# A change to a kernel

A Trainium2 kernel in raw Bass. Each change is traced through the code before it is run; then its result is given, and at the end why.

## The inputs

From the reference program:

~~~python
kernel_name = 'mk_metaformer_d2_conv_nchw128_r2_895375'
~~~

The reference program's inputs, by name, type and shape:

~~~text
x: float32 [8, 64, 112, 112]
L0_conv_wq: float32 [32, 64]
L0_conv_wk: float32 [32, 64]
L0_conv_wv: float32 [32, 64]
L0_conv_wo: float32 [64, 32]
L0_conv_bn_gamma: float32 [64]
L0_conv_bn_beta: float32 [64]
L0_conv_bn_mean: float32 [64]
L0_conv_bn_var: float32 [64]
L0_ffn_router_w: float32 [64, 8]
L0_ffn_router_b: float32 [8]
L0_ffn_expert_w: float32 [8, 64, 64]
L0_ffn_expert_b: float32 [8, 64]
L1_conv_pos: float32 [1, 64, 8, 8]
L1_conv_W_in: float32 [64, 256]
L1_conv_conv_w: float32 [128, 4]
L1_conv_conv_b: float32 [128]
L1_conv_W_xproj: float32 [128, 36]
L1_conv_W_dt: float32 [4, 128]
L1_conv_b_dt: float32 [128]
L1_conv_A_log: float32 [128, 16]
L1_conv_Dp: float32 [128]
L1_conv_W_out: float32 [128, 64]
L1_ffn_gate_w: float32 [32, 64]
L1_ffn_gate_b: float32 [32]
L1_ffn_weight1: float32 [32, 65, 256]
L1_ffn_weight2: float32 [32, 257, 64]
~~~

## The kernel

This version passes the check below. Parts that the changes do not touch are left out, as marked.

~~~python
from contextlib import ExitStack
import concourse.bass as bass
from concourse import mybir
F32 = mybir.dt.float32
BF16 = mybir.dt.bfloat16
U32 = mybir.dt.uint32
ALU = mybir.AluOpType
ACT = mybir.ActivationFunctionType
AX = mybir.AxisListType
P = 128
C = 64
WIN = 7
WT = WIN * WIN
WP = 64
NE = 8
WS = 8
ST = WS * WS
CONV = 4
NS = 16
RK = 4
DI = 128
EC = 32
HID = 256
TOPK = 8
BANK = 512
SLOTS = 2
RESET = 1.0e15
BIG = 1.0e30
# ... lines 29 to 35 stand in the diff
def banks(n):
    return [(a, min(a + BANK, n)) for a in range(0, n, BANK)]
def program(nc, x, wq, wk, wv, wo, gamma, beta, mean, var, router_w, router_b, expert_w, expert_b,
            pos, w_in, conv_w, conv_b, w_xproj, w_dt, b_dt, a_log, d_skip, w_out,
            gate_w, gate_b, weight1, weight2, out, x2, x3, logits, tokens):
    B, _, H, W = x.shape
    HW = H * W
    NP = B // 2
    TA = WIN * W
    NWA = W // WIN
    SA = H // WIN
    TB = WS * W
    NWB = W // WS
    SB = H // WS
    NCH = TB // P
    ROWS = WIN
    GB = NE * ROWS * 2
    def pairs(t):
        return t.rearrange("(k i) c h w -> k (i c) (h w)", i=2)
    x_v, out_v = pairs(x), pairs(out)
    with ExitStack() as top:
        def sbuf(name, shape, dt=F32, on=top):
            return on.enter_context(nc.sbuf_tensor(name, shape, dt))
        def psum(name, shape, dt=F32, on=top):
            return on.enter_context(nc.psum_tensor(name, shape, dt))
        phase_sems = []
        def new_sem(name, turn=0):
            handle = nc.alloc_semaphore(name=name)
            phase_sems.append(handle)
            if turn:
                nc.sync.sem_inc(handle, turn)
            return handle
        def end_phase():
            nc.clear_and_free_semaphores(phase_sems)
            phase_sems.clear()
            nc.all_engine_barrier()
        def new_sems(name, n=SLOTS, turn=0):
            return [new_sem(f"{name}{i}", turn) for i in range(n)]
        ident = sbuf("ident", [P, P])
# ... lines 75 to 90 stand in the diff
        conv_bias = sbuf("conv_bias", [P, 1])
        wx = sbuf("wx", [P, RK + 2 * NS])
        wx4 = sbuf("wx4", [RK, P])
        wdt = sbuf("wdt", [RK, DI])
        w_dt_full = sbuf("w_dt_full", [P, DI])
        dt_bias = sbuf("dt_bias", [P, 1])
        decay = sbuf("decay", [P, 4, 4])
        spread = sbuf("spread", [P, 4, P])
        w_bc = sbuf("w_bc", [P, 4, 2 * NS])
        rows_bc = sbuf("rows_bc", [P, 8, P], BF16)
        fold = sbuf("fold", [P, 32])
        skip = sbuf("skip", [P, P])
        skip_col = sbuf("skip_col", [P, 1])
        w_out_t = sbuf("w_out_t", [P, C])
        w_gate = sbuf("w_gate", [P, 2 * EC])
        b_gate = sbuf("b_gate", [2 * EC, 1])
# ... lines 107 to 112 stand in the diff
            wk_t = sbuf("wk_t", [C // 2, C], on=st)
            wo_t = sbuf("wo_t", [C // 2, C], on=st)
            bn_row = sbuf("bn_row", [P, 4, C], on=st)
            inv_row = sbuf("inv_row", [P, C], on=st)
            tmp_row = sbuf("tmp_row", [P, C], on=st)
            rest = sbuf("rest", [48, P], on=st)
            rest2 = sbuf("rest2", [48, P], on=st)
            fold4 = sbuf("fold4", [P, 4, 32], on=st)
            w_in_t = sbuf("w_in_t", [P, 2 * DI], on=st)
            taps = sbuf("taps", [P, DI, CONV], on=st)
            pq = psum("pq", [P, BANK], on=st)
            pv = psum("pv", [P, BANK], on=st)
            pd = psum("pd", [P, BANK], on=st)
            zeroed = new_sem("setup_zeroed")
            loaded = new_sem("setup_loaded")
            masks = new_sem("setup_masks")
            acts = new_sem("setup_acts")
            prods = new_sem("setup_prods")
            dves = new_sem("setup_dves")
            loads = []
            for i in range(2):
                c0 = C * i
                loads += [
                    (wq2[:, i, :], wq), (wv2[:, i, :], wv),
                    (w_router[c0:c0 + C, NE * i:NE * i + NE], router_w),
                    (w_exp[c0:c0 + C, :, c0:c0 + C], expert_w.rearrange("e d c -> d e c")),
# ... lines 139 to 143 left out
                for part in range(3):
                    r0 = 16 * part + NE * i
                    loads.append((b_exp[r0:r0 + NE, c0:c0 + C], expert_b))
# ... lines 147 to 152 left out
            loads += [
                (wk_t[:, :], wk), (wo_t[:, :], wo.rearrange("o m -> m o")),
                (b_router[:, :], router_b.partition_broadcast(P)),
# ... lines 156 to 162 left out
            with nc.Block() as block:
# ... lines 164 to 171 left out
                def _(pool):
# ... lines 173 to 181 left out
                    for t in (ident, ident_bf, pick, spread, fold4, average, rows_bc):
# ... lines 183 to 189 left out
                    for part in range(3):
                        mark(pick[:].rearrange("r e (i c) -> r e i c", i=2), [[-1, NE], [-NE, 2], [0, C]], -16 * part)
                    for part in (0, 2, 3):
                        mark(rows_bc[:].rearrange("r m (n j) -> r m n j", j=32), [[-4, 8], [-1, 4], [0, 32]], -32 * part)
                    link(g.iota(rank8[:], pattern=[[-1, NE]], base=NE, channel_multiplier=0,
# ... lines 195 to 212 left out
                def _(dve):
                    v = nc.vector
                    for t in (w_router, w_exp, b_exp, w_gate, w_qk, w_vo, w_z, w_conv):
# ... lines 216 to 229 left out
                    link(v.tensor_tensor(inv_row[:], inv_row[:], bn_row[:, 0, :], ALU.mult))
                    link(v.tensor_tensor(tmp_row[:], inv_row[:], bn_row[:, 2, :], ALU.mult))
                    for c0 in (0, C):
                        link(v.tensor_tensor(shift[:, c0:c0 + C], bn_row[:, 1, :], tmp_row[:], ALU.subtract))
                    for c0 in (0, C):
                        s = slice(c0, c0 + C)
                        link(v.tensor_scalar(w_qk[s, s], pq[s, 0:C], float(C // 2) ** -0.5, None, ALU.mult))
                        link(v.tensor_tensor(w_vo[s, s], pv[s, 0:C], inv_row[s, :], ALU.mult))
                    link(v.tensor_copy(b_exp3[:, 0, :], b_exp[:]))
                    link(v.tensor_tensor(rest[:], b_exp[:], b_exp3[:, 0, :], ALU.subtract))
                    link(v.tensor_copy(b_exp3[:, 1, :], rest[:]))
                    link(v.tensor_tensor(rest2[:], rest[:], b_exp3[:, 1, :], ALU.subtract))
                    link(v.tensor_copy(b_exp3[:, 2, :], rest2[:]))
                    for i in range(2):
                        q = slice(C * i, C * i + C)
                        link(v.tensor_copy(w_z[q, i, :], w_in_t[q, DI:2 * DI]))
                        for k in range(CONV):
                            q = slice(C * ((i + k // 2) % 2), C * ((i + k // 2) % 2) + C)
                            link(v.tensor_tensor(w_conv[q, i, k % 2, :], w_in_t[q, 0:DI], taps[q, :, k], ALU.mult))
                    link(v.tensor_copy(w_dt_full[:], pd[:, 0:DI]))
                    link(v.tensor_scalar(decay[:], decay[:], -1.0, -1e-12, ALU.mult, ALU.min))
                    for part in range(4):
                        link(v.tensor_copy(w_bc[:, part, :], wx[:, RK:RK + 2 * NS]))
                    link(v.tensor_reduce(fold[:], fold4[:].rearrange("p n j -> p j n"), AX.X, ALU.add))
                    link(v.tensor_scalar(skip[:], ident[:], skip_col[:, 0:1], None, ALU.mult))
        def phase_a():
            HALF = SA // SLOTS
            with ExitStack() as st:
# ... lines 258 to 272 left out
                lg = sb("a_lg", [W, 2 * WIN, NE])
                ex = sb("a_ex", [W, 2 * WIN, NE])
                cd = sb("a_cd", [W, 2 * WIN, NE])
                o1 = sb("a_o1", [W, 2 * WIN, NE])
                o2 = sb("a_o2", [W, 2 * WIN, NE])
# ... lines 278 to 282 left out
                def sems(name, turn=1):
                    return new_sems("a_" + name, SLOTS, turn)
                pads_zero = new_sem("a_pads")
                x_loaded, stored = sems("loaded", 16), sems("stored", 16)
                xc_ready, sq_ready, var_ready, ln_ready, rstd_ready = (sems(n) for n in ("xc", "sq", "var", "ln", "rstd"))
                xw_ready = sems("xw", 2)
                t_ready, ts_ready, score_ready, max_ready, sub_ready, exp_ready, sum_ready, rec_ready, prob_ready = (
                    sems(n) for n in ("t", "ts", "score", "max", "sub", "exp", "sum", "rec", "prob"))
                tr_ready, pt_ready, v_ready, vw_ready, o_ready, x1_ready = (
                    sems(n) for n in ("tr", "pt", "v", "vw", "o", "x1"))
                xc2_ready, sq2_ready, var2_ready, ln2_ready, rstd2_ready, xn_ready = (
                    sems(n) for n in ("xc2_", "sq2_", "var2_", "ln2_", "rstd2_", "xn"))
                rout_ready, expl_ready, gtr_ready, gt_ready = (sems(n) for n in ("rout", "expl", "gtr", "gt"))
                small = sems("small", SMALL)
                gate_ready, xg_ready, moe_ready = (sems(n, NE) for n in ("gate", "xg", "moe"))
                acc_ready, res_ready = sems("acc"), sems("res")
# ... lines 299 to 311 left out
                with nc.Block() as block:
# ... lines 313 to 377 left out
                    def _(dve):
                        v = nc.vector
                        shape = [W, 2 * WIN, NE]
                        rank = rank8[0:W, :].unsqueeze(1).broadcast_to(shape)
                        bias = b_router[0:W, :].unsqueeze(1).broadcast_to(shape)
                        def half(s, it, m, im):
# ... lines 384 to 394 left out
                            def experts(lo, hi):
                                for x in range(lo, hi):
                                    dve.wait_ge(gate_ready[m], NE * im + x + 1)
                                    if x >= 2:
                                        dve.wait_ge(moe_ready[m], NE * im + x - 1)
                                    v.tensor_tensor(xg[2 * m + x % 2][:], xn[m][:], pb[m][:, 0:TA], ALU.mult).then_inc(xg_ready[m], 1)
                            if m is not None:
                                dve.wait_ge(rout_ready[m], im + 1)
                                v.tensor_tensor(lg[m][:], pa[m][0:W, 0:2 * WIN * NE].rearrange("p (r e) -> p r e", e=NE), bias,
                                                ALU.add).then_inc(small[m], 1)
# ... lines 405 to 409 left out
                                v.scalar_tensor_tensor(cd[m][:], lg[m][:], 0.0, rank, ALU.is_ge, ALU.mult).then_inc(small[m], 1)
# ... lines 411 to 416 left out
                                v.scalar_tensor_tensor(lg[m][:], o1[m][:], -BIG, lg[m][:], ALU.mult, ALU.add).then_inc(small[m], 1)
# ... lines 418 to 422 left out
                                v.tensor_tensor(cd[m][:], cd[m][:], rank, ALU.mult).then_inc(small[m], 1)
# ... lines 424 to 428 left out
                                v.tensor_tensor(o1[m][:], o1[m][:], o2[m][:], ALU.add).then_inc(small[m], 1)
                                chain(13)
                                v.tensor_tensor(o1[m][:], o1[m][:], ex[m][:], ALU.mult).then_inc(small[m], 1)
                                chain(14)
                                v.tensor_reduce(g1[m][:], o1[m][:], AX.X, ALU.add).then_inc(small[m], 1)
                                chain(15)
                                v.reciprocal(g1[m][:], g1[m][:]).then_inc(small[m], 1)
                            if s is not None:
                                dve.wait_ge(rstd_ready[s], it + 1)
                                for side in range(2):
                                    ws = slice(side * (NWA // 2), (side + 1) * (NWA // 2))
                                    v.tensor_tensor(by_win(xw[s][:, side::2, :]), win(pa[s][:, 0:TA])[:, :, ws], win(sq[s])[:, :, ws],
                                                    ALU.mult).then_inc(xw_ready[s], 1)
                            if m is not None:
                                chain(16)
                                v.tensor_tensor(o1[m][:], o1[m][:], wide, ALU.mult).then_inc(small[m], 1)
# ... lines 445 to 463 left out
                            if s is not None:
                                dve.wait_ge(exp_ready[s], it + 1)
                                v.tensor_reduce(sm[s][:], pr[s][:, :, 0:WT], AX.X, ALU.add).then_inc(sum_ready[s], 1)
# ... lines 467 to 469 left out
                                v.tensor_tensor(pr[s][:, :, 0:WT], pr[s][:, :, 0:WT], row_max, ALU.mult).then_inc(prob_ready[s], 1)
                            if m is not None:
                                experts(3, 4)
                            if s is not None:
                                dve.wait_ge(v_ready[s], it + 1)
                                v.tensor_tensor(vw[s][:], pa[s][:, 0:NWA * WP].rearrange("p (w t) -> p w t", t=P),
                                                shift[:].unsqueeze(1).broadcast_to([P, NWA // 2, P]), ALU.add).then_inc(vw_ready[s], 1)
                            if m is not None:
                                experts(4, 6)
                            if s is not None:
                                dve.wait_ge(o_ready[s], it + 1)
                                v.tensor_tensor(win(x1[s]), by_win(pb[s][:].rearrange("p (w t) -> p w t", t=WP)), win(xt[s]),
                                                ALU.add).then_inc(x1_ready[s], 1)
                            if m is not None:
                                experts(6, 8)
                            if s is not None:
                                dve.wait_ge(rstd2_ready[s], it + 1)
                                v.tensor_tensor(xn[s][:], pa[s][:, 0:TA], sq[s][:], ALU.mult).then_inc(xn_ready[s], 1)
                            if m is not None:
                                dve.wait_ge(acc_ready[m], im + 1)
                                dve.wait_ge(stored[m], 16 * im)
                                v.tensor_tensor(res[m][:], pa[m][:, 0:TA], x1[m][:], ALU.add).then_inc(res_ready[m], 1)
# ... lines 492 to 494 left out
                    def _(pe):
# ... lines 496 to 500 left out
                        def half(s, it, m, im):
                            def spread_gate(x):
                                for a, b in banks(TA):
                                    last = mm(pb[m][:, a:b], pick[:, x, :], gt[m][:, a:b], start=True, stop=True)
                                last.then_inc(gate_ready[m], 1)
                            def experts(lo, hi):
                                for x in range(lo, hi):
                                    pe.wait_ge(xg_ready[m], NE * im + x + 1)
                                    if x < NE - 1:
                                        spread_gate(x + 1)
                                    for a, b in banks(TA):
                                        last = mm(pa[m][:, a:b], w_exp[:, x, :], xg[2 * m + x % 2][:, a:b],
                                                  start=(x == 0), stop=False)
                                    last.then_inc(moe_ready[m], 1)
                            if s is not None:
# ... lines 516 to 521 left out
                                for a, b in banks(NWA * WP):
                                    last = mm(pb[s][:, a:b], w_qk[:], xw[s][:].rearrange("p w t -> p (w t)")[:, a:b],
# ... lines 524 to 544 left out
                            if s is not None:
                                pe.wait_ge(sub_ready[s], it + 1)
                                for w in range(NWA // 2):
                                    last = mm(pa[s][:, w * P:(w + 1) * P], xw[s][:, 2 * w:2 * w + 2, :].rearrange("p w t -> p (w t)"),
                                              w_vo[:], start=True, stop=True)
# ... lines 550 to 581 left out
                            if m is not None:
                                experts(7, 8)
                                for n in range(3):
                                    for a, b in banks(TA):
                                        last = mm(pa[m][:, a:b], b_exp3[:, n, :], gt[m][:, a:b], start=False, stop=(n == 2))
                                last.then_inc(acc_ready[m], 1)
                            if s is not None:
                                pe.wait_ge(xn_ready[s], it + 1)
                                for r in range(WIN):
                                    last = mm(pa[s][0:W, r * 2 * NE:(r + 1) * 2 * NE], xn[s][:, r * W:(r + 1) * W], w_router[:],
# ... lines 592 to 595 left out
        def phase_b():
# ... lines 597 to 624 left out
            with ExitStack() as st:
                def sb(name, shape, dt=F32):
                    return sbuf("b_" + name, shape, dt, st)
                def ring(name, n):
                    return [sb(f"{name}{i}", [P, TB]) for i in range(n)]
                def sem(name, turn=1):
                    return new_sem("b_" + name, turn)
                def sems(name, n=2, turn=1):
                    return [sem(f"{name}{i}", turn) for i in range(n)]
                xt = sb("x", [P, TB])
                xr = sb("xr", [P, TB])
                sq = sb("sq", [P, TB])
                xc = sb("xc", [P, TB])
                seq = [sb(f"seq{i}", [P, NWB, CONV - 1 + ST]) for i in range(2)]
                resets = sb("resets", [P, NWB])
                x3s = sb("x3s", [P, TB])
                sq2 = sb("sq2", [P, TB])
                xl = sb("xl", [P, TB])
                lg = sb("lg", [2 * EC, TB])
                tok = sb("tok", [P, TB])
                gate = ring("gate", 2)
                gate_next = sb("gate_next", [P, TB])
                yz = ring("yz", 2)
                u = ring("u", 2)
                dt = ring("dt", 2)
                dtu = ring("dtu", 2)
                rest = sq
                parts = [sb(f"parts{i}", [P, TB], BF16) for i in range(2)]
                dts = ring("dts", 4)
                dus = ring("dus", 4)
# ... lines 655 to 662 stand in the diff
                pads_zero = sem("pads", 0)
                x_loaded, xr_loaded, x3_stored, lg_stored = (sem(n, 16) for n in ("loaded", "xrl", "x3st", "lgst"))
                tok_stored = sem("tokst", 32)
                shifted = sem("shifted", 32)
                made = sems("made", NW)
                moved = sems("moved", NW)
                sq_ready, rstd_ready, xn_ready = (sem(n) for n in ("sq", "rstd", "xn"))
                seq_ready = sems("seq")
                abs_ready, e_ready, l_ready, dt_ready, dtu_ready, reset_ready = (
# ... lines 672 to 679 stand in the diff
                sq2_ready, rstd2_ready, xl_ready = (sem(n) for n in ("sq2", "rstd2", "xl"))
                nc.all_engine_barrier()
                def win(t):
                    return t[:, 0:TB].rearrange("p (r w c) -> p r w c", r=WS, c=WS)
                def seqs(t):
                    return t[:, 0:TB].rearrange("p (w r c) -> p r w c", r=WS, c=WS)
                tokens_v = tokens.rearrange("(i r p) c -> i p r c", i=2, p=P)
                def used(it, s, n):
                    return it * (TILES // n) + s // n
                def wait_made(eng, core, name, it, kind):
                    w, c = place(core, name, it, kind)
                    eng.wait_ge(made[w], c + 2)
                    return ww[w]
                def wait_moved(eng, core, name, it, kind):
                    w, c = place(core, name, it, kind)
                    eng.wait_ge(moved[w], c + 2)
                def read(core, name, it, kind):
                    return moved[place(core, name, it, kind)[0]]
                def before(i, it, kind):
                    if i:
                        return 0, it, kind
                    return (-1, it, kind) if kind == FIRST else (1, it - 1, MIDDLE)
                def wait_spread(eng, name, t, i, it, kind):
                    if t < (3 if name == "dt" else 1):
# ... lines 704 to 711 left out
                with nc.Block() as block:
# ... lines 713 to 735 left out
                            wait_moved(sp, core, "out", it - (core == 2), kind)
                            sp.dma_start(x3[:, bass.ds(p * TB, TB)], x3s[:]).then_inc(x3_stored, 16)
                        def store_rest(core, it, kind):
                            p = it - 2
                            wait_moved(sp, core, "lgp", it - (core == 2), kind)
                            sp.dma_start(logits[:, bass.ds(p * TB, TB)], lg[:]).then_inc(lg_stored, 16)
                            wait_moved(sp, core, "tok1", it - (core == 2), kind)
                            for i in range(2):
                                sp.dma_start(tokens_v[i, :, bass.ds(p * NCH, NCH), :],
                                             tok[:].rearrange("p (n i c) -> p n i c", i=2, c=C)[:, :, i, :]).then_inc(tok_stored, 16)
                        sp.dma_start(xt[:], x2[:, 0:TB]).then_inc(x_loaded, 16)
                        shift_seq(1)
                        turn(1, FIRST)
                        with sp.Fori(2, N) as it:
                            turn(it, MIDDLE)
                        turn(N, LAST)
                        store(2, N + 1, LAST)
                        store_rest(2, N + 1, LAST)
                        sp.wait_ge(x3_stored, 16 * (N + 1))
                        sp.wait_ge(lg_stored, 16 * (N + 1))
                        sp.wait_ge(tok_stored, 32 * (N + 1))
                    @block.gpsimd
                    def _(pool):
# ... lines 759 to 768 stand in the diff
                            pool.wait_ge(dtu_ready[i], o + 1)
                            first = dt[i][:].rearrange("p (w t) -> p w t", t=ST)[:, :, 0]
                            nc.gpsimd.tensor_tensor(first, first, resets[:], ALU.add).then_inc(reset_ready[i], 1)
                        def turn(it, kind):
                            for i in range(2):
                                for t in range(UNIT):
                                    tile(t, i, it, kind)
                                    if i and kind != LAST and t in (10, 12):
                                        products((t - 10) // 2, it + 1)
                        for i in range(2):
                            nc.gpsimd.memset(seq[i][:], 0.0).then_inc(pads_zero, 1)
                        nc.gpsimd.memset(resets[:], RESET).then_inc(pads_zero, 1)
                        pool.wait_ge(pads_zero, 3)
                        for i in range(2):
                            products(i, 1)
                        turn(1, FIRST)
                        with pool.Fori(2, N) as it:
                            turn(it, MIDDLE)
                        turn(N, LAST)
                    @block.scalar
                    def _(act):
                        a = nc.scalar.activation
                        def move(core, name, it, kind, dst, func=ACT.Copy, rows=P, cols=slice(0, TB), **more):
                            w = wait_made(act, core, name, it, kind)
                            a(dst, w[0:rows, cols], func, **more).then_inc(read(core, name, it, kind), 1)
                        def move_dt(core, b, name, it, kind, s):
# ... lines 795 to 807 stand in the diff
                        def norm_start(core, it, kind, o):
                            act.wait_ge(seq_ready[1], o)
                            act.wait_ge(parts_ready[1], o)
                            w = wait_made(act, core, "xc", it, kind)
                            a(sq[:], w[:, 0:TB], ACT.Square).then_inc(sq_ready, 1)
                            a(xc[:], w[:, 0:TB], ACT.Copy).then_inc(read(core, "xc", it, kind), 1)
                        def norm_ends(core, it, kind, names):
                            steps = {"var": (sq, eps_6, rstd_ready), "var2": (sq2, eps_bn, rstd2_ready)}
                            for name in names:
                                move(core, name, it, kind, steps[name][0][:], ACT.Ln, bias=steps[name][1][:])
                            for name in names:
                                wait_moved(act, core, name, it, kind)
                                a(steps[name][0][:], steps[name][0][:], ACT.Exp, scale=-0.5).then_inc(steps[name][2], 1)
                        def silus(core, it, kind, o):
                            for i in range(2):
                                act.wait_ge(skip_ready[i], o)
                                act.wait_ge(dtu_ready[i], o)
                                move(core, f"conv{i}", it, kind, u[i][:], ACT.Silu, bias=conv_bias[:])
                            act.wait_ge(yz_ready[0], o)
                            move(core, "z0", it, kind, gate[0][:], ACT.Silu)
                            act.wait_ge(gate1_ready, o)
                            move(core, "z1", it, kind, gate_next[:], ACT.Silu)
                            nc.scalar.preload_act_table_set("natural_log_exp_and_others")
                        def softplus_start(core, it, kind, o):
# ... lines 832 to 837 left out
                                a(dtu[i][:], dtu[i][:], ACT.Exp, scale=-1.0).then_inc(e_ready[i], 1)
                        def softplus_end(o):
                            for i in range(2):
                                act.wait_ge(e_ready[i], o + 1)
                                a(dtu[i][:], dtu[i][:], ACT.Ln, bias=one_col[:]).then_inc(l_ready[i], 1)
                        def high_parts(core, it, kind):
                            for i in range(2):
                                w = wait_made(act, core, f"xp{i}", it, kind)
                                a(parts[i][:], w[:, 0:TB], ACT.Copy).then_inc(high_ready[i], 1)
                        def final_norm_start(core, it, kind):
                            w = wait_made(act, core, "xc2", it, kind)
                            a(sq2[:], w[:, 0:TB], ACT.Square).then_inc(sq2_ready, 1)
                            a(xl[:], w[:, 0:TB], ACT.Copy).then_inc(read(core, "xc2", it, kind), 1)
                        def final_moves(core, it, kind, o):
                            act.wait_ge(lg_stored, 16 * o)
                            move(core, "lgp", it, kind, lg[:], ACT.Identity, rows=2 * EC, bias=b_gate[:])
                            act.wait_ge(tok_stored, 32 * o)
                            move(core, "tok0", it, kind, tok[:, 0:BANK], cols=slice(0, BANK))
                            move(core, "tok1", it, kind, tok[:, BANK:TB], cols=slice(0, TB - BANK))
                        def core(i, it, kind):
                            prepares = i == 1 and kind != LAST
                            norms = i == 0 and kind != LAST
                            finals = i == 0 and kind != FIRST
                            here = (i, it, kind)
# ... lines 862 to 868 stand in the diff
                                    move_du(i, t + 1, "du", it, kind, s - 3)
                                if t == 0:
                                    move_block(i, "C0", 0, it, kind, i, it)
                                if t == 1:
                                    move_dt(i, 3, "dt", it, kind, s - 2)
                                if t == 2:
                                    move_block(i, "B1", 1, it, kind, i, it)
                                if t == 4:
                                    move_block(i, "C1", 1, it, kind, i, it)
                                if t == 7 and prepares:
                                    silus(*here, it + 1)
                                if t == 6 + i:
                                    move_block(i, "B2", 2, it, kind, i, it)
                                if t == 7 + i:
                                    move_block(i, "C2", 2, it, kind, i, it)
                                if t == 7 and norms:
                                    norm_start(*here, it + 1)
                                if t == 8 and finals:
                                    final_norm_start(*here)
                                if t == 9 and i == 0:
                                    norm_ends(*here, ["var"] * norms + ["var2"] * finals)
                                if t == 8 and prepares:
                                    softplus_start(*here, it + 1)
                                if t == 9 and prepares:
# ... lines 893 to 914 left out
                        norm_start(*here, 1)
                        norm_ends(*here, ["var"])
                        silus(*here, 1)
                        softplus_start(*here, 1)
                        softplus_end(1)
                        high_parts(*here)
                        for b in range(3):
                            move(-1, f"ndt{b}", 0, FIRST, dts[b][:])
                        move(-1, "ndu0", 0, FIRST, dus[0][:])
                        move(-1, "nB", 0, FIRST, bt[0][:])
                        for i in range(2):
                            core(i, 1, FIRST)
                        with act.Fori(2, N) as it:
                            for i in range(2):
                                core(i, it, MIDDLE)
                        for i in range(2):
                            core(i, N, LAST)
                        final_norm_start(2, N, LAST)
                        norm_ends(2, N, LAST, ["var2"])
                        final_moves(2, N, LAST, N)
                    @block.vector
                    def _(dve):
                        v = nc.vector
                        def inputs(t, i, it, kind):
# ... lines 939 to 952 stand in the diff
                            v.tensor_tensor(xc[:], xc[:], sq[:], ALU.mult).then_inc(xn_ready, 1)
                            dve.wait_ge(xn_ready, o + 1)
                            if seq_free:
                                wait_moved(dve, before(0, it, kind)[0], "z1", *before(0, it, kind)[1:])
                            for i in range(2):
                                q = slice(C * i, C * i + C)
                                v.tensor_tensor(seq[i][q, :, CONV - 1:].rearrange("p w (r c) -> p r w c", c=WS), win(xc)[q],
                                                pos_t[q].rearrange("p (r c) -> p r c", c=WS).unsqueeze(2).broadcast_to([C, WS, NWB, WS]),
                                                ALU.add).then_inc(seq_ready[i], 1)
                        def steps(i, o, cur):
                            dve.wait_ge(l_ready[i], o + 1)
                            wait_moved(dve, cur[0], f"pre{i}", *cur[1:])
                            v.tensor_tensor(dt[i][:], dt[i][:], dtu[i][:], ALU.add).then_inc(dt_ready[i], 1)
                        def low_parts(i, o, cur):
                            h = slice(C, P)
                            w = wait_made(dve, cur[0], f"xp{i}", *cur[1:])
                            dve.wait_ge(high_ready[i], o + 1)
                            dve.wait_ge(parts_ready[1 - i], o + i)
                            v.tensor_tensor(rest[h, :], w[h, 0:TB], parts[i][h, :], ALU.subtract).then_inc(read(cur[0], f"xp{i}", *cur[1:]), 1)
                            wait_moved(dve, cur[0], f"xp{i}", *cur[1:])
                            v.tensor_copy(parts[i][h, :], rest[h, :]).then_inc(mid_ready[i], 1)
                            dve.wait_ge(mid_ready[i], o + 1)
                            q = slice(96, P)
                            v.tensor_tensor(parts[i][q, :], rest[q, :], parts[i][q, :], ALU.subtract).then_inc(parts_ready[i], 1)
                        def gated(i, o, rows):
# ... lines 978 to 980 left out
                            v.tensor_tensor(yz[i][:], yy[:, 0:TB], gate[i][:], ALU.mult).then_inc(yz_ready[i], 1)
# ... lines 982 to 985 left out
                        def residual(core, it, kind, o):
# ... lines 987 to 989 left out
                            v.tensor_tensor(win(x3s), seqs(w), win(xr), ALU.add).then_inc(read(core, "out", it, kind), 1)
                        def final_norm(core, it, kind, o):
                            dve.wait_ge(rstd2_ready, o + 1)
                            wait_moved(dve, core, "xc2", it, kind)
                            v.tensor_tensor(xl[:], xl[:], sq2[:], ALU.mult).then_inc(xl_ready, 1)
# ... lines 995 to 1028 left out
                        scan(TILES - 1, N)
# ... lines 1030 to 1033 left out
                    def _(pe):
# ... lines 1035 to 1044 left out
                        def windows(core, name, it, kind, src, weights, shifts):
                            w = product(core, name, it, kind)
                            for lo, hi in banks(TB):
                                for n, (weight, shift) in enumerate(zip(weights, shifts)):
                                    last = mm(w[:, lo:hi], weight, src[:, lo // ST:hi // ST, shift:shift + ST],
# ... lines 1050 to 1083 left out
                        def fold_row(i, it, row):
                            for b in range(4):
                                s = UNIT * i + 4 * row + b
                                pe.wait_ge(hc_ready[s % RC], used(it, s, RC) + 1)
                            for lo, hi in banks(TB):
                                for b in range(4):
                                    s = UNIT * i + 4 * row + b
                                    last = mm(yy[32 * b:32 * b + 32, lo:hi], fold[:], hc[s % RC][:, lo:hi],
# ... lines 1092 to 1205 left out
        def phase_c():
# ... lines 1207 to 1210 left out
            with ExitStack() as st:
# ... lines 1212 to 1244 left out
                chain, idx_ready, gathered, pooled, tr_ready, px_ready, h_ready, gelu_ready = (
# ... lines 1246 to 1251 left out
                for tile in range(B // IMG):
# ... lines 1253 to 1258 left out
                    with nc.Block() as block:
# ... lines 1260 to 1293 left out
                        def _(act):
# ... lines 1295 to 1298 left out
                            act.wait_ge(h_ready, tile + 1)
                            a(hid[:].rearrange("p e b -> p (e b)"), ph[:, 0:2 * EC * IMG], ACT.Gelu).then_inc(gelu_ready, 1)
                        @block.vector
                        def _(dve):
# ... lines 1303 to 1313 left out
                            v.tensor_scalar(neg[:], top[:, 0:1], -1.0, None, ALU.mult).then_inc(neg_ready, 1)
# ... lines 1315 to 1321 left out
                            link(v.tensor_scalar(idf[:], idf[:], base[:, 0:1], float(b0 // 2 * HW), ALU.add, ALU.add))
# ... lines 1323 to 1325 left out
                            v.scalar_tensor_tensor(gt[:], lt[:], 0.99 * TAKEN, gt[:], ALU.is_le, ALU.mult).then_inc(g_ready, 1)
                            link(v.reciprocal(rec[:], tot[:]))
                            dve.wait_ge(e8_ready, tile + 1)
                            link(v.tensor_scalar(p8[:], p8[:], rec[:, 0:1], None, ALU.mult))
                            dve.wait_ge(gathered, 16 * TOPK * (tile + 1))
                            link(v.tensor_scalar(pool_t[:], rows[:, 0, :], p8[:, 0:1], None, ALU.mult))
                            for m in range(1, TOPK):
                                link(v.scalar_tensor_tensor(pool_t[:], rows[:, m, :], p8[:, m:m + 1], pool_t[:], ALU.mult, ALU.add))
# ... lines 1334 to 1338 left out
                            for b in range(IMG):
                                q = slice(EC * b, EC * b + EC)
                                v.tensor_scalar(mix[q, b // 2, C * (b % 2):C * (b % 2) + C], pr[q, 0:C], rec[q, 0:1], None,
                                                ALU.mult).then_inc(mix_ready, 1)
                            for kk, turn in turns:
                                with dve.Fori(0, turn) as j:
                                    done = j + (tile * per + kk * half + 1)
                                    for s in range(2):
# ... lines 1347 to 1349 left out
                                        v.tensor_tensor(ys[s][:], py[s][:, 0:CK], xs[s][:], ALU.add).then_inc(y_ready[s], 1)
                        @block.tensor
                        def _(pe):
# ... lines 1353 to 1358 left out
                            for x in range(EC):
                                for h in range(2):
                                    at = (2 * x + h) * IMG
                                    last = mm(ph[:, at:at + IMG], w1[:, x, h * P:(h + 1) * P], by_expert[:, x, :], start=True, stop=True)
                            last.then_inc(h_ready, 1)
                            pe.wait_ge(gelu_ready, tile + 1)
                            for x in range(EC):
                                dst = po[0:C, x * IMG:(x + 1) * IMG]
                                for h in range(2):
                                    mm(dst, w2[:, x, h, :], hid[:, 2 * x + h, :], start=(h == 0), stop=False)
                                last = mm(dst, w2b[:, x, :], ones[:], start=False, stop=True)
                            last.then_inc(o_ready, 1)
                            pe.wait_ge(ot_ready, tile + 1)
                            nc.tensor.transpose(pr[0:R, 0:C], ot[:].rearrange("o b e -> o (b e)"), ident[0:C, 0:C]).then_inc(or_ready, 1)
                            pe.wait_ge(mix_ready, IMG * (tile + 1))
                            pe.wait_ge(g_ready, tile + 1)
                            for kk, turn in turns:
                                with pe.Fori(0, turn) as j:
                                    done = j + (tile * per + kk * half + 1)
                                    for s in range(2):
                                        pe.wait_ge(y_ready[s], done)
                                        for a, b in banks(CK):
                                            last = mm(py[s][:, a:b], mix[:, kk, :], gt[:, bass.ds((j * 2 + s) * CK + a, b - a)],
                                                      start=True, stop=True)
# ... lines 1383 to 1388 stand in the diff
        phase_c()
_INS = ['x', 'L0_conv_wq', 'L0_conv_wk', 'L0_conv_wv', 'L0_conv_wo', 'L0_conv_bn_gamma', 'L0_conv_bn_beta',
        'L0_conv_bn_mean', 'L0_conv_bn_var', 'L0_ffn_router_w', 'L0_ffn_router_b', 'L0_ffn_expert_w',
        'L0_ffn_expert_b', 'L1_conv_pos', 'L1_conv_W_in', 'L1_conv_conv_w', 'L1_conv_conv_b', 'L1_conv_W_xproj',
        'L1_conv_W_dt', 'L1_conv_b_dt', 'L1_conv_A_log', 'L1_conv_Dp', 'L1_conv_W_out', 'L1_ffn_gate_w',
        'L1_ffn_gate_b', 'L1_ffn_weight1', 'L1_ffn_weight2']
def kernel(**inputs):
    import numpy as _np
    import concourse.bacc as _bacc
    from concourse.bass_utils import run_bass_kernel_spmd as _run
    arrays = {f"in_{name}": _np.ascontiguousarray(inputs[name]) for name in _INS}
    nc = _bacc.Bacc("TRN2", target_bir_lowering=False, num_devices=1)
    args = [nc.dram_tensor(f"in_{name}", arrays[f"in_{name}"].shape, F32, kind="ExternalInput").ap() for name in _INS]
    b, c, h, w = arrays["in_x"].shape
    out = nc.dram_tensor("out", [b, c, h, w], F32, kind="ExternalOutput").ap()
    x2 = nc.dram_tensor("x2", [2 * c, b // 2 * h * w], F32, kind="Internal").ap()
    x3 = nc.dram_tensor("x3", [2 * c, b // 2 * h * w], F32, kind="Internal").ap()
    logits = nc.dram_tensor("logits", [2 * EC, b // 2 * h * w], F32, kind="Internal").ap()
    tokens = nc.dram_tensor("tokens", [b * h * w, C], F32, kind="Internal").ap()
    program(nc, *args, out, x2, x3, logits, tokens)
    r = _run(nc, [arrays], core_ids=[0])
    return r.results[0]["out"]
~~~

## The check

Each version is built for the chip and then run in the instruction-level simulator with its race detector on. The run must end, and the outputs must be finite and agree with the reference within bounds. A version can fail by a data race, a semaphore race, a deadlock, NaN or inf, wrong values, a read of memory that it has not written, or a refusal by the build. The simulator fills memory that was never written with NaN and refuses most reads of bytes that still belong to an earlier tile.

## Change 1, to the kernel above

~~~diff
--- before.py
+++ after.py
@@ -29,7 +29,7 @@
 UNIT = 16
 TILES = 2 * UNIT
 RA = 4
-RB = 2
+RH = 8
 RC = 8
 SMALL = 21
 TAKEN = -3.0e38
@@ -75,16 +75,6 @@
         ident_bf = sbuf("ident_bf", [P, P], BF16)
         center = sbuf("center", [P, P])
         average = sbuf("average", [P, P])
-        w_qk = sbuf("w_qk", [P, P])
-        w_vo = sbuf("w_vo", [P, P])
-        shift = sbuf("shift", [P, P])
-        w_router = sbuf("w_router", [P, 2 * NE])
-        b_router = sbuf("b_router", [P, NE])
-        rank8 = sbuf("rank8", [P, NE])
-        w_exp = sbuf("w_exp", [P, NE, P])
-        b_exp = sbuf("b_exp", [48, P])
-        b_exp3 = sbuf("b_exp3", [48, 3, P], BF16)
-        pick = sbuf("pick", [48, NE, P], BF16)
         pos_t = sbuf("pos_t", [P, ST])
         w_z = sbuf("w_z", [P, 2, DI])
         w_conv = sbuf("w_conv", [P, 2, CONV // 2, DI])
@@ -107,6 +97,17 @@
         eps_bn = sbuf("eps_bn", [P, 1])
         eps_6 = sbuf("eps_6", [P, 1])
         one_col = sbuf("one_col", [P, 1])
+        own = ExitStack()
+        w_qk = sbuf("w_qk", [P, P], on=own)
+        w_vo = sbuf("w_vo", [P, P], on=own)
+        shift = sbuf("shift", [P, P], on=own)
+        w_router = sbuf("w_router", [P, 2 * NE], on=own)
+        b_router = sbuf("b_router", [P, NE], on=own)
+        rank8 = sbuf("rank8", [P, NE], on=own)
+        w_exp = sbuf("w_exp", [P, NE, P], on=own)
+        b_exp = sbuf("b_exp", [48, P], on=own)
+        b_exp3 = sbuf("b_exp3", [48, 3, P], BF16, own)
+        pick = sbuf("pick", [48, NE, P], BF16, own)
         with ExitStack() as st:
             wq2 = sbuf("wq2", [C // 2, 2, C], on=st)
             wv2 = sbuf("wv2", [C // 2, 2, C], on=st)
@@ -655,8 +656,7 @@
                 bt = ring("bt", 2)
                 ct = ring("ct", 2)
                 aa = ring("a", RA)
-                bb = ring("b", RB)
-                hh = ring("h", RA)
+                hh = ring("h", RH)
                 hc = ring("hc", RC)
                 ww = [psum(f"b_w{i}", [P, 2 * BANK], F32, st) for i in range(NW)]
                 yy = psum("b_y", [P, 2 * BANK], F32, st)
@@ -672,8 +672,8 @@
                     sems(n) for n in ("abs", "e", "l", "dt", "dtu", "reset"))
                 high_ready, mid_ready, parts_ready, skip_ready, yz_ready = (
                     sems(n) for n in ("high", "mid", "parts", "skip", "yz"))
-                a_ready, h_ready = (sems(n, RA, TILES // RA) for n in ("a", "h"))
-                b_ready = sems("b", RB, TILES // RB)
+                a_ready = sems("a", RA, TILES // RA)
+                b_ready, h_ready = (sems(n, RH, TILES // RH) for n in ("b", "h"))
                 hc_ready = sems("hc", RC, TILES // RC)
                 gate1_ready = sem("gate1")
                 folded = sem("fold", 8)
@@ -759,10 +759,10 @@
                         def tile(t, i, it, kind):
                             s = UNIT * i + t
                             wait_block(pool, "C", t, i, it, kind)
-                            pool.wait_ge(h_ready[s % RA], used(it, s, RA) + 1)
+                            pool.wait_ge(h_ready[s % RH], used(it, s, RH) + 1)
                             if t % 4 == 0:
                                 pool.wait_ge(folded, 8 * it + s // 4 - RC // 4 + 1)
-                            nc.gpsimd.tensor_tensor(hc[s % RC][:], hh[s % RA][:], ct[t // 4 % 2][:], ALU.mult).then_inc(hc_ready[s % RC], 1)
+                            nc.gpsimd.tensor_tensor(hc[s % RC][:], hh[s % RH][:], ct[t // 4 % 2][:], ALU.mult).then_inc(hc_ready[s % RC], 1)
                         def products(i, o):
                             pool.wait_ge(dt_ready[i], o + 1)
                             nc.gpsimd.tensor_tensor(dtu[i][:], dt[i][:], u[i][:], ALU.mult).then_inc(dtu_ready[i], 1)
@@ -795,13 +795,13 @@
                             act.wait_ge(a_ready[s % RA], used(it, s, RA) + 1)
                             move(core, f"{name}{b}", it, kind, dts[b][:])
                         def move_du(core, b, name, it, kind, s):
-                            act.wait_ge(b_ready[s % RB], used(it, s, RB) + 1)
+                            act.wait_ge(b_ready[s % RH], used(it, s, RH) + 1)
                             move(core, f"{name}{b}", it, kind, dus[b][:])
                         def move_block(core, name, m, it, kind, i, cur):
                             if cur is not None:
                                 s = UNIT * i + 4 * (m - 2) + 3
                                 if "B" in name:
-                                    act.wait_ge(b_ready[s % RB], used(cur, s, RB) + 1)
+                                    act.wait_ge(b_ready[s % RH], used(cur, s, RH) + 1)
                                 else:
                                     act.wait_ge(hc_ready[s % RC], used(cur, s, RC) + 1)
                             move(core, name, it, kind, (bt if "B" in name else ct)[m % 2][:])
@@ -862,7 +862,7 @@
                             for t in range(UNIT):
                                 s = UNIT * i + t
                                 wait_spread(act, "dt", t, *here)
-                                act.wait_ge(h_ready[s % RA], used(it, s, RA))
+                                act.wait_ge(h_ready[(s - RA) % RH], used(it, s - RA, RH) + 1)
                                 a(aa[s % RA][:], dts[t % 4][:], ACT.Exp,
                                   scale=decay[:, t % 4, t // 4:t // 4 + 1]).then_inc(a_ready[s % RA], 1)
                                 if t in (0, 1, 2):
@@ -939,14 +939,13 @@
                             s = UNIT * i + t
                             wait_spread(dve, "du", t, i, it, kind)
                             wait_block(dve, "B", t, i, it, kind)
-                            dve.wait_ge(h_ready[(s - RB) % RA], used(it, s - RB, RA) + 1)
-                            v.tensor_tensor(bb[s % RB][:], dus[t % 4][:], bt[t // 4 % 2][:], ALU.mult).then_inc(b_ready[s % RB], 1)
+                            dve.wait_ge(hc_ready[(s - RH) % RC], used(it, s - RH, RC) + 1)
+                            v.tensor_tensor(hh[s % RH][:], dus[t % 4][:], bt[t // 4 % 2][:], ALU.mult).then_inc(b_ready[s % RH], 1)
                         def scan(s, it):
                             dve.wait_ge(a_ready[s % RA], used(it, s, RA) + 1)
-                            dve.wait_ge(b_ready[s % RB], used(it, s, RB) + 1)
-                            dve.wait_ge(hc_ready[(s - RA) % RC], used(it, s - RA, RC) + 1)
-                            v.tensor_tensor_scan(hh[s % RA][:], aa[s % RA][:], bb[s % RB][:], 0.0,
-                                                 ALU.mult, ALU.add).then_inc(h_ready[s % RA], 1)
+                            dve.wait_ge(b_ready[s % RH], used(it, s, RH) + 1)
+                            v.tensor_tensor_scan(hh[s % RH][:], aa[s % RA][:], hh[s % RH][:], 0.0,
+                                                 ALU.mult, ALU.add).then_inc(h_ready[s % RH], 1)
                         def norm(core, it, kind, o, seq_free):
                             dve.wait_ge(rstd_ready, o + 1)
                             wait_moved(dve, core, "xc", it, kind)
@@ -1383,6 +1382,7 @@
                                         last.then_inc(y_prod[s], 1)
         end_phase()
         phase_a()
+        own.close()
         end_phase()
         phase_b()
         end_phase()
~~~

### Trace

1. Hunks in order.
- Constants: `RB = 2` goes, `RH = 8` comes.
- Ten tensors from `w_qk` to `pick` leave `top` and are allocated on `own`, after `one_col` and before the setup stack.
- Phase B rings: `bb` (2) is dropped and `hh` grows from `RA` = 4 to `RH` = 8.
- Semaphores: `b_ready` goes from 2 to 8 and `h_ready` from 4 to 8, each pre-set to `TILES // RH` = 4.
- Pool `tile`: slot and wait move to `RH`.
- Scalar: `move_du`, `move_block` and the exp wait are re-indexed.
- Vector: `inputs` writes into `hh` and waits on `hc_ready`. `scan` works in place and loses its `hc_ready` wait.
- `own.close()` is placed between `phase_a()` and `end_phase()`.

2. Space. `TB = WS * W`, with W divisible by 7 and 8. `TB` must be a multiple of 128 for `NCH = TB // P` and fit `[P, 2 * BANK]`, which gives W = 112, TB = 896 and 3584 B per ring tile. Phase B grows by (8 − 6) × 3584 = 7168 B. The `own` bytes are 512·3 (`w_qk`, `w_vo`, `shift`) + 64 + 32 + 32 + 4096 (`w_exp`) + 512 + 768 (`b_exp3`) + 2048 (`pick`) = 9088 B. Phase B therefore ends 1920 B lower than before. Setup and phase A hold the same total.

3. Could the moved tensors be freed out of stack order, or be overlaid too early? They are opened after the last `top` tensor printed. The setup `st` and phase A's `st` open and close above them. `own.close()` precedes every phase B allocation. Phase B's first writes come after `end_phase()`, which runs `nc.all_engine_barrier()`, and after phase B's own `nc.all_engine_barrier()`. Phase A's own scratch is recycled at that same boundary.

4. Does anything after phase A read these ten names? The printed phase B lines use `pos_t`, `decay`, `conv_bias`, `eps_6`, `eps_bn`, `fold`, `b_gate` and `one_col`; `shift` in `windows` is a loop variable. The printed phase C lines use `ident` and local tiles. The remaining lines of both phases are left out, and no printed line reads an `own` tensor late. Whether a left-out line still names `RB` or `bb` cannot be seen either. The call `sbuf("pick", [48, NE, P], BF16, own)` matches the signature `(name, shape, dt, on)`.

5. Semaphore arithmetic. `used(it, s, 8)` is 4·it + s//8, and `it` starts at 1.
- `b_ready[0]` starts at 4. Tile s=0 raises it to 5, and `scan(0, 1)` waits for 4+0+1 = 5.
- s=8 raises it to 6, and its wait is 4+1+1 = 6.
- s=31, it=1: slot 7, wait 4+3+1 = 8, the fourth increment over 4.
- it=2, s=0: wait 9, the fifth increment.
- it=N, s=31: wait 4N+4, equal to the pre-set 4 plus 4N.

`h_ready` and the pool wait follow the same numbers. Ten semaphores are added.

6. Slot reuse of `hh`. Can `inputs(s)` overwrite a tile that the pool still reads? The new line is `dve.wait_ge(hc_ready[(s - RH) % RC], used(it, s - RH, RC) + 1)`.
- s=0, it=1: slot 0, 4−1+1 = 4, met by the pre-set; the slot is fresh.
- s=8: slot 0, 5, raised by the pool's product of tile 0, whose instruction reads `hh[0]`.
- s=16: 6, tile 8.
- it=2, s=0: 8−1+1 = 8, tile 24 of turn 1 (4+4).

The increment sits on the reading instruction, so it marks the end of that read. The pool itself waited for `h_ready`, so the previous scan's write to the slot is ordered too.

7. In-place scan. `scan` waits for `b_ready[s % RH]`, so the same-engine read after write is closed by a semaphore, which the Trainium skill on VectorE requires because the pipeline flush alone does not make it safe. Output and second input are the identical access pattern. Is there a half-split hazard? The skill ties that overlap hazard to the 2-port modes, which use both ports for one source; a scan takes two tensors, `aa` and `hh`. The value is aa·state + hh, with element k of `hh` needed only for output k. Shape, dtype and memory equal those of the old `bb` operand. The skill states no scan-specific rule on aliasing; element-for-element in-place operands already occur in `v.tensor_tensor(xc[:], xc[:], sq[:], ...)`.

8. Pool against scan. Pool reads `hh[s % 8]` after `h_ready[s % RH]` reaches used+1. Between `b_ready` and `h_ready` the slot holds the raw product. Could a stale count let the pool read that? At s=8 the pool needs `h_ready[0]` ≥ 6, and only the second scan in slot 0 gives 6, so the raw product cannot be taken for h.

9. Scalar's `aa` reuse. The old wait meant scan s−4. New: `h_ready[(s - RA) % RH]`, `used(it, s - RA, RH) + 1`.
- s=0: slot 4, 4−1+1 = 4, pre-set.
- s=4: slot 0, 5, scan 0.
- s=12: slot 0, 4+1+1 = 6, scan 8.
- it=2, s=0: slot 4, 8, scan 28 of turn 1 (4 pre-set plus tiles 4, 12, 20, 28).

This is exact, and `scan` is the instruction reading `aa[s % 4]`.

10. Other `b_ready` waits. `move_du` at t=0, s=0 uses s−3 = −3: slot 5, 4−1+1 = 4 in turn 1, and 8 in turn 2, tile 29. At i=1, t=0 it uses tile 13: slot 5, 4+1+1 = 6, from tiles 5 and 13. `move_block` with m=1, i=0 uses s = −1, slot 7. m=2, i=0 uses 3, slot 3, 5. Each names the last tile that read the buffer, and VectorE's queue is strict FIFO, so the earlier readers of the block have gone before it.

11. Removed waits. `inputs` lost `h_ready[s-2]`, whose job was the `bb` slot, now gone. `scan` lost `hc_ready[s-4]`, which guarded a 4-slot `hh`; step 6 covers the 8-slot ring. Does another access lean on that wait by chain? `hc` overwrites wait on `folded`, `ct` overwrites on `hc_ready`, `u` on `dtu_ready` and `skip_ready`. Printed `norm`, `steps` and `low_parts` name their own semaphores. The waits of `gated` are left out.

12. Deadlock. Tile s now needs product s−8, while the old chain needed product s−4 before scan s. With inputs about one tile ahead, the old order already implied a newer product before input s. The pool's `folded` wait and PE's `fold_row` waits are unchanged. The new edges are looser, so no cycle is added by them. Only VectorE increments `b_ready` and `h_ready` after the pre-set, so no wait has two sources.

13. Weighing. No printed line yields a fault. The riskiest new access is `inputs` overwriting `hh[s % RH]` while pool may read it, closed by the `hc_ready[(s - RH) % RC]` wait. The remaining doubt is a left-out late reader of an `own` tensor, or an ordering that hung on the dropped scan wait. The forecast is that the version should pass.

Verdict before the run: it passes the check (chance of passing: 88 in 100).

### Result

The version passed the check.

## Why change 1 passed

A near version deadlocked:

~~~text
DeadlockException: Deadlock detected!
simulate(): machine quiescent with 10 timeline(s) still parked — deadlock:
  The program has branches, so an instruction said to be still to come may never run.
  Core 0: ACT is stuck at I-2495 (Activation, kernel.py:866): b_h4 (Sem156) is 4 and must be >= 5. Everything found on this core that adds to it has run; SP I-1946 (EventSemaphore) is the last in program order.
  Core 0: PL is stuck at I-2090 (EventSemaphore, just before kernel.py:765): b_h4 (Sem156) is 4 and must be >= 5. Everything found on this core that adds to it has run; SP I-1946 (EventSemaphore) is the last in program order.
[cut]
~~~

From that version to this one:

~~~diff
--- before.py
+++ after.py
@@ -946,5 +946,5 @@
                             dve.wait_ge(b_ready[s % RH], used(it, s, RH) + 1)
                             v.tensor_tensor_scan(hh[s % RH][:], aa[s % RA][:], hh[s % RH][:], 0.0,
-                                                 ALU.mult, ALU.add).then_inc(h_ready[s % RA], 1)
+                                                 ALU.mult, ALU.add).then_inc(h_ready[s % RH], 1)
                         def norm(core, it, kind, o, seq_free):
                             dve.wait_ge(rstd_ready, o + 1)
~~~

The easiest break is the count kept per `hh` slot. The ring grew to `RH` = 8 while `aa` stayed at `RA` = 4, so one scan line carries both moduli. The line that keeps it right is `.then_inc(h_ready[s % RH], 1)`: each of the eight semaphores starts at `TILES // RH` = 4 and gains four per turn, which is what `used(it, s, RH) + 1` expects.

The near version incremented `h_ready[s % RA]`, so slots 4 to 7 never rose. Its message shows `b_h4` at 4 and needing 5. Two waits ask for that in turn 1. Pool's `tile` at s=4 needs `used(1, 4, 8) + 1` = 5. The exp wait at s=8 uses slot (8−4) % 8 = 4 and also needs 5. Both PL and ACT are reported stuck there, and only the pre-set from SP had added to it.

Reuse of a slot is safe because `inputs` waits for `hc_ready[(s - RH) % RC]`, raised by the Pool product that read the slot. The in-place scan is preceded by `dve.wait_ge(b_ready[s % RH], ...)`, the semaphore that the VectorE page asks for on a same-engine read after write. The deciding rule comes from the code: an increment must name the slot that its waits name.

The trace in hindsight. The forecast was right. Steps 6, 8 and 9 decided it: the pool's product frees a slot, only the scan of that slot raises `h_ready`, and the exp wait still names scan s−4. Recounted, the 9088 and 7168 bytes, the waits 5, 6, 8 and 9, and the ten added semaphores all hold. 

Steps 4 and 11 rested on left-out lines (late readers of `own` tensors, a surviving `RB` or `bb`, the waits of `gated`). The pass settles these for the simulator. It also settles the aliased scan operands of step 7 there; on a chip that is not run.

To carry over. When a ring changes size beside another that does not, check that the increment, the pre-set and every wait of each semaphore family use the same modulus, and run the first slot beyond the old size by hand.
